# Transformer block with masked cross-attention, second attention and ternary feed-forward

A Trainium2 kernel in raw Bass, and a series of changes to it. Each change is traced through the code, then its result is given.

The kernel walks 16 batches, 15 in a `Fori` loop and one unrolled after it, and in each streams a 1601-row context through four tiles in two alternating buffers. ScalarE writes a high part `c_hi` and VectorE the remainder `c_lo`, and TensorE forms key and value projections from three products of the parts. In a batch, each key or value projection or transposed probability block is a numbered fill of PSUM bank 4, 5 or 6, emptied by ScalarE or VectorE as `ring` assigns; a key fill is read by both. Scores, softmax, transposes and the weighted sum over values run for eight head pairs, with `probT` held in four rotating buffers. All order between engines comes from explicit counting semaphores such as `filled`, `emptied`, `hi_ready`, `lo_ready`, `pv_done` and `o_taken`.

## The inputs

The reference program's inputs, by name, type and shape:

~~~text
x: float32 [16, 64, 512]
ctx_1024: float32 [16, 1601, 512]
mask_1x1xSxS2_if1: int32 [1, 1, 64, 1601]
L0_xattn_w_q: float32 [512, 512]
L0_xattn_b_q: float32 [512]
L0_xattn_w_k: float32 [512, 512]
L0_xattn_b_k: float32 [512]
L0_xattn_w_v: float32 [512, 512]
L0_xattn_b_v: float32 [512]
L0_xattn_w_o: float32 [512, 512]
L0_xattn_b_o: float32 [512]
L0_attn_wq: float32 [512, 512]
L0_attn_bq: float32 [512]
L0_attn_wk: float32 [512, 512]
L0_attn_bk: float32 [512]
L0_attn_wv: float32 [512, 512]
L0_attn_bv: float32 [512]
L0_attn_wo: float32 [512, 512]
L0_attn_bo: float32 [512]
L0_attn_rot_cos: float32 [2048, 16]
L0_attn_rot_sin: float32 [2048, 16]
L0_ffn_w_gate: float32 [2048, 512]
L0_ffn_w_up: float32 [2048, 512]
L0_ffn_w_down: float32 [512, 2048]
~~~

## The kernel

This version passes the check below. Parts that the changes do not touch are left out, as marked.

~~~python
from contextlib import ExitStack
import numpy as np
import concourse.bass as bass
import concourse.mybir as mybir
P = 128
B, S, D = 16, 64, 512
H, DK = 16, 32
S2 = 1601
FF = 2048
NC = D // DK
FFN_W = FF * D // 128
KC = D // P
ROWS = B * S
RT = ROWS // P
G = D // P
PAIRS = H // 2
CH = -(-S2 // P)
S2P = S2 + S2 % 2
SB = 4
SW = -(-S2P // (2 * SB)) * 2
S2W = SB * SW
TILE_CHUNKS = [3, 3, 3, 4]
TILES = len(TILE_CHUNKS)
TILE_OFF = [P * sum(TILE_CHUNKS[:j]) for j in range(TILES)]
TILE_COLS = [min(S2P, TILE_OFF[j] + P * TILE_CHUNKS[j]) - TILE_OFF[j] for j in range(TILES)]
TILE_MAX = max(TILE_COLS)
TILE_C0 = [sum(TILE_CHUNKS[:j]) for j in range(TILES)]
LATE_V = range(TILE_C0[-1], CH)
EARLY_K = range(0, 2)
BANK = 512
BIG = 3.0e38
MASKED = 1.0e9
PADDED = 4.0e9
EPS = 1e-5
QSCALE = float(DK) ** -0.5
MAGIC = 1.5 * 2.0 ** 23
# ... lines 37 to 40 left out
ALU = mybir.AluOpType
ACT = mybir.ActivationFunctionType
AX = mybir.AxisListType
def chunk_rows(c):
    return min(P, S2 - P * c)
class Ring:
    def __init__(self, banks, engines):
        self.banks, self.engines = banks, engines
    def bank(self, n):
        return self.banks[n % len(self.banks)]
    def emptied(self, n):
        return sum(e == self.engines[n] for e in self.engines[:n + 1])
def batch_fills(last):
    out = []
    for j in range(TILES):
        if j:
            out += [("k", j, g) for g in range(G)]
        if j < TILES - 1:
            out += [("v", j, c) for c in range(TILE_C0[j], TILE_C0[j] + TILE_CHUNKS[j])]
    out += [("v", TILES - 1, c) for c in LATE_V[0:2]]
    for p in range(PAIRS - 1):
        out += [("v", TILES - 1, c) for c in LATE_V[p + 2:p + 3]]
        out += [("t", p, q) for q in range(4)]
    if not last:
        out += [("k", 0, g) for g in EARLY_K]
    out += [("t", PAIRS - 1, q) for q in range(4)]
    if not last:
        out += [("k", 0, g) for g in range(G) if g not in EARLY_K]
    return out
def build(nc, x, ctx, mask, xw_q, xb_q, xw_k, xb_k, xw_v, xb_v, xw_o, xb_o,
          aw_q, ab_q, aw_k, ab_k, aw_v, ab_v, aw_o, ab_o, rot_c, rot_s,
          w_gate, w_up, w_down, out):
    with ExitStack() as whole:
        def sem(name):
            return whole.enter_context(nc.semaphore(name))
        PS = whole.enter_context(nc.psum_tensor("PS", [P, 8, BANK], F32))
        base = -(-nc.sbuf_base // 32) * 32
        size = (nc.sbuf_usable_end - base) // 32 * 32
        whole.enter_context(nc.sbuf_tensor("slab", [P, size], mybir.dt.uint8))
        base = -(-base // 32) * 32
        class Area:
            def __init__(self, start, end=size):
                self.at, self.end = start, end
            def put(self, name, shape, dt=F32):
                n = int(np.prod(shape[1:])) * (2 if dt == BF16 else 4)
                t = nc.alloc_sbuf_tensor_at(name, shape, dt, offset=base + self.at)
                self.at += -(-n // 32) * 32
                assert self.at <= self.end, (name, self.at, self.end)
                return t
# ... lines 90 to 200 left out
        emptied = {"act": emptied_act, "dve": emptied_dve}
        SB0 = 0
        OB = 7
        PRE_FILLS = [("x", t) for t in range(RT)] + [("q", g, h) for g in range(G) for h in range(2)] \
            + [("k", 0, g) for g in range(G)]
        pre_ring = Ring([4, 5, 6], ["dve" if f[0] == "k" else "act" if n % 2 == 0 else "dve"
                                    for n, f in enumerate(PRE_FILLS)])
        body_fills = {last: batch_fills(last) for last in (False, True)}
        NF = len(body_fills[False])
        ring = Ring([4, 5, 6], ["dve" if f[0] == "k" else "act" if n % 2 == 0 else "dve"
                                for n, f in enumerate(body_fills[False])])
        NE = {e: ring.engines.count(e) for e in ("act", "dve")}
        PRE_E = {e: pre_ring.engines.count(e) for e in ("act", "dve")}
        PRE_F = len(PRE_FILLS)
        PRE_K, NK = G, TILES * G
        def wait_bank_free(pe, b, n):
            if n >= 3:
                prev, back = n - 3, 0
            else:
                prev, back = max(m for m in range(NF) if m % 3 == n), 1
            e = ring.engines[prev]
            pe.wait_ge(emptied[e], b * NE[e] + (PRE_E[e] + ring.emptied(prev) - back * NE[e]))
        def wait_fill_emptied(eng, b, n):
            e = ring.engines[n]
            eng.wait_ge(emptied[e], b * NE[e] + (PRE_E[e] + ring.emptied(n)))
        def wait_filled(eng, b, n):
            eng.wait_ge(filled, b * NF + (PRE_F + n + 1))
        def by_bank(t):
            return t[:, :].rearrange("p (n c) -> p n c", n=SB)
        def scores_of(p):
            return PS[:, SB0:SB0 + SB, 0:SW]
        def split_products(pe, psum, pairs):
            n = len(pairs)
            for i, (lh, ll, rh, rl) in enumerate(pairs):
                pe.matmul(psum, lh, rh, start=(i == 0), stop=False)
                pe.matmul(psum, lh, rl, start=False, stop=False)
                last = pe.matmul(psum, ll, rh, start=False, stop=(i == n - 1))
            return last
        def key_fill(pe, bank, j, g):
            cols = TILE_COLS[j]
            gs = slice(g * P, (g + 1) * P)
            return split_products(pe, PS[:, bank, 0:cols], [
                (wk_hi[:, k, gs], wk_lo[:, k, gs], c_hi[j % 2][:, k, 0:cols], c_lo[j % 2][:, k, 0:cols])
                for k in range(KC)])
        def value_fill(pe, bank, j, c):
            m = chunk_rows(c)
            cs = slice((c - TILE_C0[j]) * P, (c - TILE_C0[j]) * P + m)
            return split_products(pe, PS[0:m, bank, :], [
                (c_hi[j % 2][:, k, cs], c_lo[j % 2][:, k, cs], wv_hi[:, k, :], wv_lo[:, k, :])
                for k in range(KC)])
        def pe_batch(pe, b, last):
            fills = body_fills[last]
            at = {f: n for n, f in enumerate(fills)}
            def scores(p):
                if p == 0:
                    pe.wait_ge(qblk_ready, b + 1)
                    wait_fill_emptied(pe, b, at[("k", TILES - 1, G - 1)])
                pe.wait_ge(capped, b * PAIRS + (p + 1))
                for q in range(SB):
                    keys_of = slice(q * SW, (q + 1) * SW)
                    mm = split_products(pe, PS[:, SB0 + q, 0:SW], [
                        (qblk_hi[:, p, :], qblk_lo[:, p, :], kT_hi[:, p // 2, keys_of], kT_lo[:, p // 2, keys_of])])
                mm.then_inc(qk_done, 1)
            def turn(p):
                pe.wait_ge(prob_ready, b * PAIRS + (p + 1))
                for q in range(4):
                    n = at[("t", p, q)]
                    wait_bank_free(pe, b, n)
                    for c in range(4 * q, min(4 * q + 4, CH)):
                        m = chunk_rows(c)
                        mm = pe.transpose(PS[0:m, ring.bank(n), (c % 4) * P:(c % 4) * P + P],
                                          prob[p % 2][:, c * P:c * P + m], ident[:, :])
                    mm.then_inc(filled, 1)
            def weigh(g, half):
                if half == 0:
                    for q in range(4):
                        wait_fill_emptied(pe, b, at[("t", 2 * g + 1, q)])
                    pe.wait_ge(o_taken, b * G + (g + 1))
                for c in (range(0, 7), range(7, CH))[half]:
                    m = chunk_rows(c)
                    for i in range(2):
                        p = 2 * g + i
                        mm = pe.matmul(PS[64 * i:64 * i + 64, OB, 0:P],
                                       v_sb[0:m, c, 64 * p:64 * p + 64], probT[p % 4][0:m, c, :],
                                       start=(c == 0), stop=(c == CH - 1))
                if half == 1:
                    mm.then_inc(pv_done, 1)
            def keys(j, groups):
                for g in groups:
                    n = at[("k", j, g)]
                    wait_bank_free(pe, b, n)
                    key_fill(pe, ring.bank(n), j, g).then_inc(filled, 1)
            def values(j, chunks):
                for c in chunks:
                    n = at[("v", j, c)]
                    wait_bank_free(pe, b, n)
                    value_fill(pe, ring.bank(n), j, c).then_inc(filled, 1)
            for j in range(TILES):
                if j:
                    pe.wait_ge(hi_ready, b * TILES + (j + 1))
                    pe.wait_ge(lo_ready, b * TILES + (j + 1))
                    keys(j, range(G))
                if j < TILES - 1:
                    values(j, range(TILE_C0[j], TILE_C0[j] + TILE_CHUNKS[j]))
            values(TILES - 1, LATE_V[0:1])
            scores(0)
            values(TILES - 1, LATE_V[1:2])
            for p in range(1, PAIRS):
                scores(p)
                values(TILES - 1, LATE_V[p + 1:p + 2])
                if p >= 3:
                    weigh((p - 3) // 2, (p - 3) % 2)
                turn(p - 1)
            weigh(G - 2, 1)
            if not last:
                pe.wait_ge(hi_ready, b * TILES + (TILES + 1))
                pe.wait_ge(lo_ready, b * TILES + (TILES + 1))
                keys(0, EARLY_K)
            turn(PAIRS - 1)
            if not last:
                keys(0, range(EARLY_K[-1] + 1, G))
            weigh(G - 1, 0)
            weigh(G - 1, 1)
        def empty_key(eng_name, eng, src, j, g):
            cols = slice(TILE_OFF[j], TILE_OFF[j] + TILE_COLS[j])
            hi, lo = kT_hi[:, g, cols], kT_lo[:, g, cols]
            src = src[:, 0:TILE_COLS[j]]
            if eng_name == "act":
                return eng.activation(hi, src, ACT.Identity, bias=bk_col[:, g:g + 1])
            return eng.scalar_tensor_tensor(out=lo, in0=src, scalar=bk_col[:, g:g + 1], in1=hi.bitcast(F32),
                                            op0=ALU.add, op1=ALU.subtract)
        def copy(eng_name, eng, dst, src):
            if eng_name == "act":
                return eng.activation(dst, src, ACT.Copy)
            return eng.tensor_copy(dst, src)
        def fills_before_key(n):
            return sum(f[0] == "k" for f in body_fills[False][:n])
        def empty_fill(eng_name, eng, b, n, fill):
            kind, j, i = fill
            wait_filled(eng, b, n)
            if kind == "k":
                if j == 0:
                    eng.wait_ge(qk_done, b * PAIRS + PAIRS)
                key = PRE_K + 1 + fills_before_key(n)
                if eng_name == "act":
                    empty_key(eng_name, eng, PS[:, ring.bank(n), :], j, i).then_inc(key_hi_ready, 1)
                    return
                eng.wait_ge(key_hi_ready, b * NK + key)
                ins = empty_key(eng_name, eng, PS[:, ring.bank(n), :], j, i)
            elif kind == "v":
                if j == 0:
                    eng.wait_ge(pv_done, b * G + 1)
                m = chunk_rows(i)
                ins = copy(eng_name, eng, v_sb[0:m, i, :], PS[0:m, ring.bank(n), :])
            else:
                if j >= 4:
                    eng.wait_ge(pv_done, b * G + j // 2)
                else:
                    eng.wait_ge(pv_done, b * G + 1)
                if i < 3:
                    dst = probT[j % 4][:, 4 * i:4 * i + 4, :].rearrange("p c n -> p (c n)")
                    src = PS[:, ring.bank(n), :]
                else:
                    m = chunk_rows(CH - 1)
                    dst, src = probT[j % 4][0:m, CH - 1, :], PS[0:m, ring.bank(n), 0:P]
                ins = copy(eng_name, eng, dst, src)
            ins.then_inc(emptied[eng_name], 1)
        def side_batch(eng_name, eng, b, last):
            fills = body_fills[last]
            at = {f: n for n, f in enumerate(fills)}
            value_fills = [("v", TILES - 1, c) for c in LATE_V]
            def empty(which):
                for n, f in enumerate(fills):
                    if (ring.engines[n] == eng_name or f[0] == "k") and which(f):
                        empty_fill(eng_name, eng, b, n, f)
            def split(j):
                jj, nb = j % TILES, j // TILES
                cols = TILE_COLS[jj]
                hi = c_hi[jj % 2][:, :, 0:cols]
                eng.wait_ge(tile_done_fill(b, j - 2)[0], tile_done_fill(b, j - 2)[1])
                if eng_name == "act":
                    eng.wait_ge(c_loaded[jj % 2], b * (16 * TILES // 2) + 16 * (nb * TILES // 2 + jj // 2 + 1))
                    eng.activation(hi, c_raw[jj % 2][:, :, 0:cols], ACT.Copy).then_inc(hi_ready, 1)
                else:
                    eng.wait_ge(hi_ready, b * TILES + (j + 1))
                    eng.tensor_tensor(c_lo[jj % 2][:, :, 0:cols], c_raw[jj % 2][:, :, 0:cols],
                                      hi.bitcast(F32), ALU.subtract).then_inc(lo_ready, 1)
            def tile_done_fill(b, j):
                n = at[("v", j, TILE_C0[j] + TILE_CHUNKS[j] - 1)]
                return filled, b * NF + (PRE_F + n + 1)
            def soften(p):
                if eng_name == "dve":
                    eng.wait_ge(qk_done, b * PAIRS + (p + 1))
                    if p >= 2:
                        wait_filled(eng, b, at[("t", p - 2, 3)])
                    eng.memset(tick[:, :], 0.0)
                    eng.tensor_tensor_reduce(by_bank(prob[p % 2]), scores_of(p), by_bank(nmask), 1.0, BIG,
                                             ALU.add, ALU.min, nmax[:, p % 2:p % 2 + 1]).then_inc(capped, 1)
                else:
                    eng.wait_ge(capped, b * PAIRS + (p + 2))
                    eng.activation(prob[p % 2][:, :], prob[p % 2][:, :], ACT.Exp, scale=-1.0,
                                   bias=nmax[:, p % 2:p % 2 + 1],
                                   accum_out=rsum[:, p % 2:p % 2 + 1]).then_inc(exp_done, 1)
            def normalise(p):
                if eng_name == "dve":
                    eng.wait_ge(exp_done, b * PAIRS + (p + 1))
                    eng.reciprocal(rinv[:, p % 2:p % 2 + 1], rsum[:, p % 2:p % 2 + 1]).then_inc(rinv_ready, 1)
                    eng.wait_ge(rinv_ready, b * PAIRS + (p + 1))
                    eng.tensor_scalar(prob[p % 2][:, :], prob[p % 2][:, :], rinv[:, p % 2:p % 2 + 1], None,
                                      ALU.mult).then_inc(prob_ready, 1)
            def take_output(g):
                if eng_name == "act":
                    eng.wait_ge(pv_done, b * G + (g + 2))
                    for i in range(4):
                        r = slice(32 * i, 32 * i + 32)
                        ins = eng.activation(featT[r, g, bass.ds(b * S, S)],
                                             PS[r, OB, 64 * (i % 2):64 * (i % 2) + 64],
                                             ACT.Identity, bias=bv_col[r, g:g + 1])
                    ins.then_inc(o_taken, 1)
            empty(lambda f: f[0] == "v" and f[1] == 0)
            for j in range(1, TILES - 1):
                empty(lambda f, j=j: f[0] == "k" and f[1] == j)
                empty(lambda f, j=j: f == ("v", j, TILE_C0[j]))
                split(j + 1)
                empty(lambda f, j=j: f[0] == "v" and f[1] == j and f[2] > TILE_C0[j])
            empty(lambda f: f[0] == "k" and f[1] == TILES - 1)
            empty(lambda f: f in value_fills[0:1])
            soften(0)
            empty(lambda f: f in value_fills[1:2])
            normalise(0)
            for p in range(1, PAIRS):
                soften(p)
                empty(lambda f, p=p: f in value_fills[p + 1:p + 2])
                empty(lambda f, p=p: f[0] == "t" and f[1] == p - 1)
                normalise(p)
                if p == 5 and not last:
                    split(TILES)
                if p >= 4 and p % 2 == 0:
                    take_output((p - 4) // 2)
            take_output(G - 2)
            if not last:
                empty(lambda f: f[0] == "k" and f[1] == 0 and f[2] in EARLY_K)
            empty(lambda f: f[0] == "t" and f[1] == PAIRS - 1)
            if not last:
                empty(lambda f: f[0] == "k" and f[1] == 0 and f[2] not in EARLY_K)
                split(TILES + 1)
                if eng_name == "dve":
                    spread_q(eng, b + 1, b * 2 + 2)
            take_output(G - 1)
# ... lines 450 to 453 left out
            def block(t, i):
                return t[32 * i:32 * i + 32, :, :].rearrange("p (g t) c -> p g t c", t=2)[
                    :, :, i // 2, 64 * (i % 2):64 * (i % 2) + 64]
# ... lines 457 to 466 left out
        def load_tile(sp, b, j):
            cols = TILE_COLS[j]
            src = ctx[b, :, :, TILE_OFF[j]:TILE_OFF[j] + cols] if isinstance(b, int) else \
                ctx[bass.ds(b, 1), :, :, TILE_OFF[j]:TILE_OFF[j] + cols].rearrange("o p k c -> p (o k) c")
            sp.dma_start(c_raw[j % 2][:, :, 0:cols], src).then_inc(c_loaded[j % 2], 16)
        def empty_pre(name, eng, n, f):
            src = PS[:, pre_ring.bank(n), :]
# ... lines 474 to 485 left out
            else:
# ... lines 487 to 491 left out
                ins = empty_key(name, eng, src, 0, f[2])
            ins.then_inc(emptied[name], 1)
        def layernorm_stats(dve, src, loaded, value, stat, mv, r, step, sqrt_sem, sqrt_value, base):
            n = [base]
            def link(ins):
                n[0] += 1
                ins.then_inc(step, 1)
# ... lines 499 to 542 left out
        SMALL_LOADS = [(bias_rep["xo"], xb_o), (bias_rep["v"], ab_v), (bias_rep["o"], ab_o), (bq_c, ab_q),
                       (bk_c, ab_k), (rc, rot_c), (rs, rot_s)]
        SMALLS = len(SMALL_LOADS)
        v_scratch = nc.dram_tensor("v_scratch", [ROWS, D], F32).ap()
        SUM_STEPS, TOTAL_STEPS, SCALE_STEPS = [0, 5, 10], [1, 6, 11], [1, 6, 11]
        WEIGHT_STEPS, CLAMP_STEPS = [2, 7, 12], [2, 7, 12]
# ... lines 549 to 562 left out
        V_READ = (B - 1) * NF + PRE_F + 1 + body_fills[True].index(("v", TILES - 1, CH - 1))
        K_READ = (B - 1) * NF + PRE_F + 1 + body_fills[True].index(("k", TILES - 1, G - 1))
        STEPS = 2 * PAIRS
        def pe_tail(pe):
            def ring_wait(r, em, n):
                if n >= len(r.banks):
                    prev = n - len(r.banks)
                    pe.wait_ge(em[r.engines[prev]], r.emptied(prev))
            def chunks4(psum, lhs, rhs):
                for k in range(KC):
                    mm = pe.matmul(psum, lhs(k), rhs(k), start=(k == 0), stop=(k == KC - 1))
                return mm
            pe.wait_ge(o_taken, B * G + 1)
            for n, (kind, t, _) in enumerate(FILLS2):
# ... lines 577 to 587 left out
                elif kind == "v":
                    if t == 0:
                        pe.wait_ge(aw_loaded["v"], 16)
                        pe.wait_ge(emptied2["act"], ring2.emptied(at2[("h", RT - 1)]))
                    mm = chunks4(bank, lambda k: featT[:, k, rows], lambda k: aw["v"][:, k, :])
                else:
# ... lines 594 to 603 left out
                mm.then_inc(filled2, 1)
            pe.wait_ge(emptied2["act"], ring2.engines.count("act"))
            pe.wait_ge(emptied2["dve"], ring2.engines.count("dve"))
            for st in range(STEPS + 2):
                if st < STEPS:
# ... lines 609 to 709 left out
            def scale_weights(i, raw):
                act.wait_ge(wmean_step, 2 * i + 2)
                for q in range(4):
                    part = slice(q * FF, (q + 1) * FF)
                    act.activation(raw[:, part], raw[:, part], ACT.Copy, scale=wscale[:, i:i + 1],
                                   bias=MAGIC).then_inc(w_scaled, 1)
# ... lines 716 to 764 left out
            def total(i):
                pool.wait_ge(wsum_ready, i + 1)
                pool.partition_all_reduce(wtot[:, i:i + 1], wsum[:, i:i + 1], P,
                                          bass.bass_isa.ReduceOp.add).then_inc(wtot_ready, 1)
# ... lines 769 to 781 left out
        def dve_tail(dve):
# ... lines 783 to 816 left out
            def weigh_up(i, raw):
                dve.wait_ge(raw_loaded[i], 16)
                dve.tensor_reduce(wsum[:, i:i + 1], raw[:, :], AX.X, ALU.add,
                                  apply_absolute_value=True).then_inc(wsum_ready, 1)
            def weight_scale(i):
                dve.wait_ge(wtot_ready, i + 1)
                dve.tensor_scalar(wmean[:, i:i + 1], wtot[:, i:i + 1], 1.0 / (FF * D), 1e-5, ALU.mult,
                                  ALU.max).then_inc(wmean_step, 1)
                dve.wait_ge(wmean_step, 2 * i + 1)
                dve.reciprocal(wscale[:, i:i + 1], wmean[:, i:i + 1]).then_inc(wmean_step, 1)
            def clamp_weights(i, raw):
                for q in range(4):
                    part = slice(q * FF, (q + 1) * FF)
                    dve.wait_ge(w_scaled, 4 * i + q + 1)
                    dve.tensor_scalar(raw[:, part], raw[:, part], MAGIC + 1.0, MAGIC - 1.0, ALU.min,
                                      ALU.max).then_inc(w_clamped, 1)
            def ternary(i, raw, tern):
                dve.wait_ge(w_clamped, 4 * i + 4)
                dve.tensor_scalar(tern[:, :], raw[:, :], -MAGIC, None, ALU.add).then_inc(tern_ready, 1)
            def take_outputs(r):
                u, half = divmod(r, 2)
                dve.wait_ge(pv2_done, 4 * r + 4)
                dve.wait_ge(rl2_ready, 4 * r + 4)
                for j in range(4):
                    for i in range(2):
                        rows = slice(64 * i, 64 * i + 64)
                        o = h_sb[rows, 2 * j + u, half * 256:half * 256 + 256].rearrange("p (h d) -> p h d", d=DK)
                        src = PS[rows, j, :].rearrange("p (h i d) -> p h i d", i=2, d=DK)[:, :, i, :]
                        w = rl2[rows, u, 8 * half:8 * half + 8, j].unsqueeze(2).to_broadcast([64, 8, DK])
                        ins = dve.tensor_tensor(o, src, w, ALU.mult)
                ins.then_inc(o2_taken, 1)
            for st in range(STEPS + 1):
                if st < STEPS:
                    bank = PS[:, 4 + st % 2, :].rearrange("p (a k) -> p a k", k=S)
                    dve.wait_ge(s2_done, st + 1)
                    dve.tensor_reduce(m2[:, st % 2, :], bank, AX.X, ALU.max).then_inc(max2_ready, 1)
                    dve.wait_ge(max2_ready, st + 1)
                    if st >= 2:
                        dve.wait_ge(turned2, st - 1)
                    dve.tensor_tensor(p2[st % 2][:, :, :], bank,
                                      m2[:, st % 2, :].unsqueeze(2).to_broadcast([P, 8, S]),
                                      ALU.subtract).then_inc(shifted2, 1)
                if st >= 1:
                    t = st - 1
                    u, hp = divmod(t, PAIRS)
                    dve.wait_ge(exp2_done, t + 1)
                    dve.tensor_reduce(l2[:, t % 2, :], p2[t % 2][:, :, :], AX.X, ALU.add).then_inc(sum2_ready, 1)
                    dve.wait_ge(sum2_ready, t + 1)
                    dve.reciprocal(rl2[:, u, 2 * hp:2 * hp + 2, :].rearrange("p h j -> p (h j)"),
# ... lines 866 to 882 left out
            for n, (kind, t, e) in enumerate(FILLS3):
                src = PS[:, ring3.bank(n), :]
                if kind == "x" and t == 0:
                    layernorm_stats(dve, x_res, emptied3["dve"], RT, st2, mv2, r2, ln3_step, ln3_sqrt, 1, 0)
                    for i in range(RT):
                        dve.tensor_scalar(h_sb[:, i, :], x_res[:, i, :], mv2[:, i, 0:1], r2[4][:, i:i + 1],
                                          ALU.subtract, ALU.mult).then_inc(h3_ready, 1)
                    dve.wait_ge(h3_ready, RT)
                    dve.tensor_reduce(am[:, :], h_sb[:, :, :], AX.X, ALU.max,
                                      apply_absolute_value=True).then_inc(quant_step, 1)
                    dve.wait_ge(quant_step, 1)
                    dve.tensor_scalar(am[:, :], am[:, :], 1e-5, None, ALU.max).then_inc(quant_step, 1)
                    dve.wait_ge(quant_step, 2)
                    dve.reciprocal(qs[:, :], am[:, :]).then_inc(quant_step, 1)
                    dve.tensor_scalar(dq[:, :], am[:, :], 1.0 / 127.0, None, ALU.mult).then_inc(quant_step, 1)
                    dve.wait_ge(quant_step, 4)
                    dve.tensor_scalar(qs[:, :], qs[:, :], 127.0, None, ALU.mult).then_inc(quant_step, 1)
                    dve.tensor_scalar(dq_gate[:, :], dq[:, :], wmean[:, 0:1], None, ALU.mult).then_inc(quant_step, 1)
                    dve.tensor_scalar(dq_up[:, :], dq[:, :], wmean[:, 1:2], None, ALU.mult).then_inc(quant_step, 1)
                    dve.wait_ge(quant_step, 7)
                    for i in range(RT):
                        if i >= 2:
                            dve.wait_ge(filled3, at3[("x", i - 2)] + 1)
                        dve.tensor_scalar(q_tmp[i % 2][:, :], h_sb[:, i, :], qs[:, i:i + 1], MAGIC, ALU.mult,
                                          ALU.add).then_inc(rounded, 1)
                        dve.wait_ge(rounded, i + 1)
                        dve.tensor_scalar(hq[i % 2][:, :], q_tmp[i % 2][:, :], -MAGIC, 127.0, ALU.add,
# ... lines 910 to 912 left out
                if kind == "z":
                    dve.wait_ge(o_added, t + 1)
                    dve.wait_ge(filled3, n + 1)
                    dve.tensor_tensor(x_res[:, t, :], src, x_res[:, t, :], ALU.add).then_inc(emptied3["dve"], 1)
                elif kind == "up":
                    t, i = t
                    g = gated[t % 2][:, i * BANK:(i + 1) * BANK]
                    dve.wait_ge(emptied3["act"], ring3.emptied(at3[("gate", (t, i))]))
                    dve.wait_ge(filled3, n + 1)
                    dve.scalar_tensor_tensor(out=g, in0=src, scalar=dq_up[:, t:t + 1], in1=g, op0=ALU.mult,
                                             op1=ALU.mult).then_inc(emptied3["dve"], 1)
                    if i == FF // BANK - 1:
                        row = gated[t % 2][:, :]
                        dve.wait_ge(emptied3["dve"], ring3.emptied(n))
                        dve.tensor_reduce(am2[:, t:t + 1], row, AX.X, ALU.max,
                                          apply_absolute_value=True).then_inc(gquant_step, 1)
                        dve.wait_ge(gquant_step, 4 * t + 1)
                        dve.tensor_scalar(am2[:, t:t + 1], am2[:, t:t + 1], 1e-5, None, ALU.max).then_inc(gquant_step, 1)
                        dve.wait_ge(gquant_step, 4 * t + 2)
                        dve.reciprocal(qs2[:, t:t + 1], am2[:, t:t + 1]).then_inc(gquant_step, 1)
                        dve.tensor_scalar(dq2[:, t:t + 1], am2[:, t:t + 1], wmean[:, 2:3], 1.0 / 127.0, ALU.mult,
                                          ALU.mult).then_inc(gquant_step, 1)
                        dve.wait_ge(gquant_step, 4 * t + 4)
                        dve.tensor_scalar(qs2[:, t:t + 1], qs2[:, t:t + 1], 127.0, None, ALU.mult).then_inc(grounded, 1)
                        dve.wait_ge(grounded, 2 * t + 1)
                        dve.tensor_scalar(row, row, qs2[:, t:t + 1], MAGIC, ALU.mult, ALU.add).then_inc(grounded, 1)
                        dve.wait_ge(grounded, 2 * t + 2)
                        if t >= 2:
# ... lines 941 to 943 left out
                else:
                    dve.wait_ge(filled3, n + 1)
                    dve.scalar_tensor_tensor(out=x_res[:, t, :], in0=src, scalar=dq2[:, t:t + 1],
                                             in1=x_res[:, t, :], op0=ALU.mult, op1=ALU.add).then_inc(emptied3["dve"], 1)
        def sync_tail(sp):
            sp.wait_ge(filled, K_READ)
# ... lines 950 to 959 left out
            for t in range(RT):
                sp.wait_ge(emptied2["dve"], ring2.emptied(at2[("v", t)]))
                sp.dma_start(v_rows[t], vst[t % 2][:, :]).then_inc(v_stored[t % 2], 16)
            for i in range(2):
# ... lines 964 to 966 left out
            for jj in range(2):
                for par in range(2):
                    sp.dma_start(v2[64 * par:64 * par + 64, jj, :, :, :].rearrange("p b h d -> p (b h) d"),
                                 v_keys[jj, par]).then_inc(v2_loaded, 16)
            sp.wait_ge(filled2, len(FILLS2))
            sp.dma_start(raw_up[:, :], w_up).then_inc(raw_loaded[1], 16)
# ... lines 973 to 975 left out
            for t in range(RT):
                sp.wait_ge(emptied3["dve"], ring3.emptied(at3[("down", t)]))
                sp.dma_start(out_rows[t], x_res[:, t, :]).then_inc(stored, 16)
            sp.wait_ge(stored, 16 * RT)
        block = whole.enter_context(nc.Block())
        @block.sync
        def _(sp):
# ... lines 983 to 989 left out
            for half in range(2):
                sp.dma_start(nmask[64 * half:64 * half + 64, 0:S2].bitcast(I32), mask).then_inc(mask_loaded, 16)
            load_tile(sp, 0, 1)
            sp.wait_ge(w_lo_ready, 1)
            sp.wait_ge(w_hi_ready, 1)
            sp.dma_start(w_raw[0][:, :, :], xw_q).then_inc(w_loaded[0], 16)
            def batch(b, last):
                fills = body_fills[last]
                for j in range(2, TILES if last else TILES + 2):
                    end = fills.index(("v", j - 2, TILE_C0[j - 2] + TILE_CHUNKS[j - 2] - 1))
                    sp.wait_ge(filled, b * NF + (PRE_F + end + 1))
                    load_tile(sp, b + j // TILES, j % TILES)
            with sp.Fori(0, B - 1) as b:
# ... lines 1003 to 1006 left out
        def _(pool):
            pool.memset(ident[:, :], 0.0).then_inc(ident_zero, 1)
            pool.wait_ge(ident_zero, 1)
            pool.affine_select(out=ident[:, :], in_=ident[:, :], compare_op=ALU.not_equal, fill=1.0,
                               base=0, pattern=[[-1, P]], channel_multiplier=1).then_inc(consts_ready, 1)
            pool.memset(any_rep[:, :], 1.0).then_inc(ones_ready, 1)
            pool.memset(qblk_hi[:, :, :].bitcast(F32), 0.0)
            pool.memset(qblk_lo[:, :, :].bitcast(F32), 0.0).then_inc(qblk_zero, 1)
            pool.memset(kT_hi[:, :, S2P:S2W].bitcast(F32), 0.0)
            pool.memset(kT_lo[:, :, S2P:S2W].bitcast(F32), 0.0)
            pool.memset(nmask[:, S2:S2W], PADDED).then_inc(pads_ready, 1)
            pool_tail(pool)
        @block.scalar
        def _(act):
            def w_high(i, dst):
                act.wait_ge(w_loaded[i], 16)
                act.activation(dst[:, :, :], w_raw[i][:, :, :], ACT.Copy).then_inc(w_hi_ready, 1)
            def first_tile(j):
                act.wait_ge(c_loaded[j], 16)
                act.activation(c_hi[j][:, :, 0:TILE_COLS[j]], c_raw[j][:, :, 0:TILE_COLS[j]],
                               ACT.Copy).then_inc(hi_ready, 1)
            w_high(0, wk_hi)
            first_tile(0)
            w_high(1, wv_hi)
            act.wait_ge(ln_step, RT + 2)
            act.activation(rt_[1][:, :], rt_[0][:, :], ACT.Sqrt).then_inc(ln_sqrt, 1)
            first_tile(1)
            for n, f in enumerate(PRE_FILLS):
                if pre_ring.engines[n] == "act" or f[0] == "k":
                    empty_pre("act", act, n, f)
            act.wait_ge(pv_done, 1)
            act.activation(row_on[:, :], PS[:, OB, 0:S], ACT.Copy).then_inc(o_taken, 1)
            with act.Fori(0, B - 1) as b:
                side_batch("act", act, b, False)
            side_batch("act", act, B - 1, True)
            act_tail(act)
        @block.vector
        def _(dve):
            def w_low(i, dst, hi):
                dve.wait_ge(w_hi_ready, i + 1)
                dve.tensor_tensor(dst[:, :, :], w_raw[i][:, :, :], hi[:, :, :].bitcast(F32),
                                  ALU.subtract).then_inc(w_lo_ready, 1)
            def first_tile(j):
                dve.wait_ge(hi_ready, j + 1)
                dve.tensor_tensor(c_lo[j][:, :, 0:TILE_COLS[j]], c_raw[j][:, :, 0:TILE_COLS[j]],
                                  c_hi[j][:, :, 0:TILE_COLS[j]].bitcast(F32), ALU.subtract).then_inc(lo_ready, 1)
            w_low(0, wk_lo, wk_hi)
            first_tile(0)
            w_low(1, wv_lo, wv_hi)
            layernorm_stats(dve, x_n, x_loaded, 16, stat, mv, rt_, ln_step, ln_sqrt, 1, 0)
            for t in range(RT):
                dve.tensor_scalar(x_n[:, t, :], x_n[:, t, :], mv[:, t, 0:1], rt_[4][:, t:t + 1],
                                  ALU.subtract, ALU.mult).then_inc(x_normed, 1)
            first_tile(1)
            dve.wait_ge(small_loaded, 48)
            dve.tensor_scalar(bq_neg[:, :], bq_col[:, :], -QSCALE, None, ALU.mult).then_inc(bias_ready, 1)
            dve.wait_ge(mask_loaded, 32)
            dve.tensor_scalar(nmask[:, 0:S2], nmask[:, 0:S2].bitcast(I32), 0.0, MASKED, ALU.is_equal,
# ... lines 1065 to 1067 left out
            dve.wait_ge(mask_step, 2)
            dve.tensor_scalar(any_key[:, :], any_key[:, :], 0.0, None, ALU.is_equal).then_inc(mask_step, 1)
            dve.wait_ge(mask_step, 3)
            dve.wait_ge(ones_ready, 1)
            dve.tensor_scalar(any_rep[:, :], any_rep[:, :], any_key[:, 0:1], None, ALU.mult).then_inc(capped, 1)
            for n, f in enumerate(PRE_FILLS):
                if pre_ring.engines[n] == "dve":
                    empty_pre("dve", dve, n, f)
            dve.wait_ge(qblk_zero, 1)
            dve.wait_ge(pads_ready, 1)
            dve.wait_ge(emptied_act, PRE_E["act"])
            dve.wait_ge(emptied_dve, PRE_E["dve"])
            dve.wait_ge(o_taken, 1)
            spread_q(dve, 0, 0)
# ... lines 1082 to 1086 left out
        def _(pe):
            pe.wait_ge(consts_ready, 1)
            for n, f in enumerate(PRE_FILLS):
                if n >= 3:
                    e = pre_ring.engines[n - 3]
                    pe.wait_ge(emptied[e], pre_ring.emptied(n - 3))
                bank = pre_ring.bank(n)
                if f[0] == "x":
# ... lines 1095 to 1103 left out
                        pe.wait_ge(emptied_act, RT // 2)
                        pe.wait_ge(emptied_dve, RT // 2)
                    for k in range(KC):
                        mm = pe.matmul(PS[:, bank, :], w_raw[0][:, k, g * P:(g + 1) * P],
                                       x_nT[:, k, h * BANK:(h + 1) * BANK], start=(k == 0), stop=(k == KC - 1))
                    mm.then_inc(filled, 1)
                else:
                    pe.wait_ge(w_hi_ready, 1)
                    pe.wait_ge(w_lo_ready, 1)
                    pe.wait_ge(hi_ready, 1)
                    pe.wait_ge(lo_ready, 1)
                    key_fill(pe, bank, 0, f[2]).then_inc(filled, 1)
            pe.wait_ge(capped, 1)
            pe.matmul(PS[:, OB, 0:S], any_rep[0:S, :], ident[0:S, 0:S], start=True, stop=True).then_inc(pv_done, 1)
            pe.wait_ge(w_hi_ready, 2)
            pe.wait_ge(w_lo_ready, 2)
            pe.wait_ge(emptied_act, PRE_E["act"])
            pe.wait_ge(emptied_dve, PRE_E["dve"])
            with pe.Fori(0, B - 1) as b:
                pe_batch(pe, b, False)
            pe_batch(pe, B - 1, True)
            pe_tail(pe)
def kernel(**inputs):
# ... lines 1127 to 1129 left out
    def columns(w, k):
        return np.ascontiguousarray(w.T.reshape(k, P, w.shape[0]).transpose(1, 0, 2))
    def by_group(v):
        return np.ascontiguousarray(v.reshape(G, P).T)
    def by_chunk(v):
        return np.ascontiguousarray(np.tile(v.reshape(NC, DK).T, (4, 1)))
    def rows(v):
        return np.ascontiguousarray(np.broadcast_to(v, (P, D)))
    def rotary(r):
        return np.ascontiguousarray(np.tile(np.repeat(r[S], 2), 4).reshape(P, 1))
# ... lines 1140 to 1159 left out
    args = [nc.dram_tensor("in_" + n, v.shape, mybir.dt.from_np(v.dtype), kind="ExternalInput").ap()
            for n, v in laid.items()]
    out = nc.dram_tensor("out_rows", (ROWS, D), F32, kind="ExternalOutput").ap()
# ... lines 1163 to 1166 left out
~~~

## The check

Each version is built for the chip and then run in the instruction-level simulator with its race detector on. The run must end, and the outputs must be finite and agree with the reference within bounds. A version can fail by a data race (a PSUM bank conflict among them), a semaphore race, a deadlock, NaN or inf, wrong values, a read of memory that it has not written, or a refusal by the build. The simulator fills memory that was never written with NaN and refuses most reads of bytes that still belong to an earlier tile.

## Change 1, to the kernel above

~~~diff
--- before.py
+++ after.py
@@ -297,8 +297,8 @@
                     value_fill(pe, ring.bank(n), j, c).then_inc(filled, 1)
             for j in range(TILES):
                 if j:
-                    pe.wait_ge(hi_ready, b * TILES + (j + 1))
-                    pe.wait_ge(lo_ready, b * TILES + (j + 1))
+                    pe.wait_ge(hi_ready, b * 2 * TILES + 2 * (j + 1))
+                    pe.wait_ge(lo_ready, b * 2 * TILES + 2 * (j + 1))
                     keys(j, range(G))
                 if j < TILES - 1:
                     values(j, range(TILE_C0[j], TILE_C0[j] + TILE_CHUNKS[j]))
@@ -313,8 +313,8 @@
                 turn(p - 1)
             weigh(G - 2, 1)
             if not last:
-                pe.wait_ge(hi_ready, b * TILES + (TILES + 1))
-                pe.wait_ge(lo_ready, b * TILES + (TILES + 1))
+                pe.wait_ge(hi_ready, b * 2 * TILES + 2 * (TILES + 1))
+                pe.wait_ge(lo_ready, b * 2 * TILES + 2 * (TILES + 1))
                 keys(0, EARLY_K)
             turn(PAIRS - 1)
             if not last:
@@ -373,17 +373,22 @@
                 for n, f in enumerate(fills):
                     if (ring.engines[n] == eng_name or f[0] == "k") and which(f):
                         empty_fill(eng_name, eng, b, n, f)
-            def split(j):
+            def split(j, half=None):
+                if half is None:
+                    split(j, 0)
+                    split(j, 1)
+                    return
+                ks = slice(half * KC // 2, (half + 1) * KC // 2)
                 jj, nb = j % TILES, j // TILES
                 cols = TILE_COLS[jj]
-                hi = c_hi[jj % 2][:, :, 0:cols]
+                hi = c_hi[jj % 2][:, ks, 0:cols]
                 eng.wait_ge(tile_done_fill(b, j - 2)[0], tile_done_fill(b, j - 2)[1])
                 if eng_name == "act":
                     eng.wait_ge(c_loaded[jj % 2], b * (16 * TILES // 2) + 16 * (nb * TILES // 2 + jj // 2 + 1))
-                    eng.activation(hi, c_raw[jj % 2][:, :, 0:cols], ACT.Copy).then_inc(hi_ready, 1)
+                    eng.activation(hi, c_raw[jj % 2][:, ks, 0:cols], ACT.Copy).then_inc(hi_ready, 1)
                 else:
-                    eng.wait_ge(hi_ready, b * TILES + (j + 1))
-                    eng.tensor_tensor(c_lo[jj % 2][:, :, 0:cols], c_raw[jj % 2][:, :, 0:cols],
+                    eng.wait_ge(hi_ready, b * 2 * TILES + (2 * j + half + 1))
+                    eng.tensor_tensor(c_lo[jj % 2][:, ks, 0:cols], c_raw[jj % 2][:, ks, 0:cols],
                                       hi.bitcast(F32), ALU.subtract).then_inc(lo_ready, 1)
             def tile_done_fill(b, j):
                 n = at[("v", j, TILE_C0[j] + TILE_CHUNKS[j] - 1)]
@@ -1024,7 +1029,7 @@
             def first_tile(j):
                 act.wait_ge(c_loaded[j], 16)
                 act.activation(c_hi[j][:, :, 0:TILE_COLS[j]], c_raw[j][:, :, 0:TILE_COLS[j]],
-                               ACT.Copy).then_inc(hi_ready, 1)
+                               ACT.Copy).then_inc(hi_ready, 2)
             w_high(0, wk_hi)
             first_tile(0)
             w_high(1, wv_hi)
@@ -1047,9 +1052,9 @@
                 dve.tensor_tensor(dst[:, :, :], w_raw[i][:, :, :], hi[:, :, :].bitcast(F32),
                                   ALU.subtract).then_inc(w_lo_ready, 1)
             def first_tile(j):
-                dve.wait_ge(hi_ready, j + 1)
+                dve.wait_ge(hi_ready, 2 * j + 2)
                 dve.tensor_tensor(c_lo[j][:, :, 0:TILE_COLS[j]], c_raw[j][:, :, 0:TILE_COLS[j]],
-                                  c_hi[j][:, :, 0:TILE_COLS[j]].bitcast(F32), ALU.subtract).then_inc(lo_ready, 1)
+                                  c_hi[j][:, :, 0:TILE_COLS[j]].bitcast(F32), ALU.subtract).then_inc(lo_ready, 2)
             w_low(0, wk_lo, wk_hi)
             first_tile(0)
             w_low(1, wv_lo, wv_hi)
@@ -1110,8 +1115,8 @@
                 else:
                     pe.wait_ge(w_hi_ready, 1)
                     pe.wait_ge(w_lo_ready, 1)
-                    pe.wait_ge(hi_ready, 1)
-                    pe.wait_ge(lo_ready, 1)
+                    pe.wait_ge(hi_ready, 2)
+                    pe.wait_ge(lo_ready, 2)
                     key_fill(pe, bank, 0, f[2]).then_inc(filled, 1)
             pe.wait_ge(capped, 1)
             pe.matmul(PS[:, OB, 0:S], any_rep[0:S, :], ident[0:S, 0:S], start=True, stop=True).then_inc(pv_done, 1)
~~~

The change makes `split` convert each context tile in two halves along `KC`, so that `hi_ready` and `lo_ready` advance by two per tile, and rescales their waits. Two things are to be checked: whether every printed wait on `hi_ready` and `lo_ready` counts two steps per tile in every batch, and whether each `c_lo` half is computed only after its own `c_hi` half is written.

`first_tile(0)` and `first_tile(1)` add 2 each, so `hi_ready` and `lo_ready` enter the loop at 4. `TILES` is 4, and a looping batch calls `split` for j = 2, 3, 4 and 5, two single steps each, which adds 8. Batch b starts at 8b + 4. The PE asks for 8b + 4, 8b + 6 and 8b + 8 at tiles 1, 2 and 3, and for 8b + 10 before `keys(0, EARLY_K)`, the end of `split(4)`. `split(5)` ends at 8b + 12, which is tile 1's demand in batch b + 1. The last batch stops at 8b + 8 and asks for no more. The prologue's 2 and `2 * j + 2` fit too.

ScalarE increments `hi_ready` on the instruction that writes a half, reaching 8b + 2j + 1 and then 8b + 2j + 2. VectorE waits for `b * 2 * TILES + (2 * j + half + 1)`, the same two numbers, before its `tensor_tensor` on the same `ks`, which is 0:2 or 2:4. Both engines first wait for tile j - 2's last value fill, so neither half overwrites data still being read.

Verdict: it passes the check.

Result: the version passed the check.

## Change 2, on top of change 1

~~~diff
--- before.py
+++ after.py
@@ -207,8 +207,8 @@
                                     for n, f in enumerate(PRE_FILLS)])
         body_fills = {last: batch_fills(last) for last in (False, True)}
         NF = len(body_fills[False])
-        ring = Ring([4, 5, 6], ["dve" if f[0] == "k" else "act" if n % 2 == 0 else "dve"
-                                for n, f in enumerate(body_fills[False])])
+        ring = Ring([4, 5, 6], ["dve" if f[0] == "k" or (f[0] == "t" and f[2] == 0) or (f[0] == "v" and f[2] % 2 == 0)
+                                else "act" for f in body_fills[False]])
         NE = {e: ring.engines.count(e) for e in ("act", "dve")}
         PRE_E = {e: pre_ring.engines.count(e) for e in ("act", "dve")}
         PRE_F = len(PRE_FILLS)
@@ -273,7 +273,7 @@
                     mm.then_inc(filled, 1)
             def weigh(g, half):
                 if half == 0:
-                    for q in range(4):
+                    for q in (0, 3):
                         wait_fill_emptied(pe, b, at[("t", 2 * g + 1, q)])
                     pe.wait_ge(o_taken, b * G + (g + 1))
                 for c in (range(0, 7), range(7, CH))[half]:
@@ -308,9 +308,11 @@
             for p in range(1, PAIRS):
                 scores(p)
                 values(TILES - 1, LATE_V[p + 1:p + 2])
-                if p >= 3:
-                    weigh((p - 3) // 2, (p - 3) % 2)
+                if p >= 3 and p % 2 == 0:
+                    weigh((p - 3) // 2, 1)
                 turn(p - 1)
+                if p >= 3 and p % 2 == 1:
+                    weigh((p - 3) // 2, 0)
             weigh(G - 2, 1)
             if not last:
                 pe.wait_ge(hi_ready, b * 2 * TILES + 2 * (TILES + 1))
@@ -438,8 +440,8 @@
                 empty(lambda f, p=p: f in value_fills[p + 1:p + 2])
                 empty(lambda f, p=p: f[0] == "t" and f[1] == p - 1)
                 normalise(p)
-                if p == 5 and not last:
-                    split(TILES)
+                if p in (3, 5) and not last:
+                    split(TILES, (p - 3) // 2)
                 if p >= 4 and p % 2 == 0:
                     take_output((p - 4) // 2)
             take_output(G - 2)
~~~

The change assigns `ring` engines by fill kind, cuts the waits in `weigh` to q = 0 and 3, moves its first half after `turn`, and spreads `split(TILES)` over two steps. Two things are to be checked: whether those two waits cover all four `probT` copies in every batch, the last included, and whether `split(TILES, 0)` writes `c_hi[0]` and `c_lo[0]` only after their last reads.

`ring` is built from `body_fills[False]`, 61 fills in which ("k", 0, 0) and ("k", 0, 1) hold indices 53 and 54 and turn 7 holds 55 to 58. In a looping batch turn 7 goes to VectorE for q = 0 and ScalarE for q = 1, 2, 3, so `for q in (0, 3):` covers it.

The last batch uses `body_fills[True]`, which lacks those keys, so turn 7 sits at 53 to 56 while `ring.engines` is unchanged. Those entries read dve, dve, dve, act: VectorE now empties q = 0, 1 and 2. `weigh(3, 0)` waits for VectorE only through index 53, and `turn(7)`'s final bank wait also asks only for 53. VectorE's next copy, q = 1, fills chunks 4 to 7 of `probT[3]`, and `range(0, 7)` reads chunk 4 with nothing ordering the two. The q = 2 copy is equally uncovered, but its chunks 8 to 11 are read later, in `weigh(3, 1)`.

`split(TILES, 0)` waits on `filled` for ("v", 2, 8), index 16, tile 2's final read of buffer 0, so that place holds. The kernel races in `weigh(3, 0)`.

Verdict: it fails with a data race.

Result: the version failed with a data race.

~~~text
RaceCondition: Single-core race (core 0)
READ(probT3_83) without proper synchronization with prior op WRITE(probT3_83) which is DVE instruction #1468, but this READ is only synchronized with DVE instructions through #1467.
Prior Instruction I-1972 : DVE TensorCopy wait:S[pv_done]>=63 out=[dt.float32@probT3_83_set+512:[[1664, 128], [1, 512]]] in=[dt.float32@PS_set+2048:[[4096, 128], [1, 512]]]  update:S[emptied_dve]++1
Current Instruction I-4437 :  PE Matmult out=[dt.float32@PS_set+265728:[[4096, 64], [1, 128]]] in=[dt.float32@probT3_83_set+512:[[1664, 128], [1, 128]], dt.float32@v_sb_64_set+2496:[[6656, 128], [1, 64]]] start_tensor_calc=False stop_tensor_calc=False tile_size=(128, 64) tile_position=(0, 64) 
~~~

## Change 3, on top of change 1

~~~diff
--- before.py
+++ after.py
@@ -313,8 +313,8 @@
                 turn(p - 1)
             weigh(G - 2, 1)
             if not last:
-                pe.wait_ge(hi_ready, b * 2 * TILES + 2 * (TILES + 1))
-                pe.wait_ge(lo_ready, b * 2 * TILES + 2 * (TILES + 1))
+                pe.wait_ge(hi_ready, b * TILES + (TILES + 1))
+                pe.wait_ge(lo_ready, b * TILES + (TILES + 1))
                 keys(0, EARLY_K)
             turn(PAIRS - 1)
             if not last:
@@ -438,8 +438,8 @@
                 empty(lambda f, p=p: f in value_fills[p + 1:p + 2])
                 empty(lambda f, p=p: f[0] == "t" and f[1] == p - 1)
                 normalise(p)
-                if p == 5 and not last:
-                    split(TILES)
+                if p in (3, 5) and not last:
+                    split(TILES, (p - 3) // 2)
                 if p >= 4 and p % 2 == 0:
                     take_output((p - 4) // 2)
             take_output(G - 2)
~~~

The change runs the two halves of `split(TILES)` at steps 3 and 5 and sets the waits before `keys(0, EARLY_K)` to one count per tile. Two things are to be checked: whether both halves of `c_hi[0]` and `c_lo[0]` are complete when `keys(0, EARLY_K)` reads them, and whether `split(TILES, 0)` overwrites those buffers only after tile 2's last reads.

The new waits ask for 4b + 5, while each looping batch adds 8, and the PE has already waited for 8b + 8 at tile 3. They therefore order nothing, and the order must come from elsewhere. VectorE's `split(4, 1)` runs at the end of step 5, after waiting for `hi_ready` at 8b + 10, which counts both ScalarE halves. Its `soften(6)` and the `capped` increment come behind both `c_lo` halves on VectorE. The Trainium skill's PSUM page calls that queue strict FIFO. The PE waits in `scores(7)` for `capped` at 8b + 8; one prologue increment is included, so that is `soften(6)`. `scores(7)` precedes `keys(0, EARLY_K)`, so all four halves are written.

`split(4, 0)` writes buffer 0, which tile 2 used. On both engines it waits on `filled` through index 16, ("v", 2, 8). Tile 2's keys are fills 10 to 13 and its values 14 to 16, and matmuls complete in program order, so every PE read is over. VectorE's own read of tile 2's `c_hi[0]` ended before the `lo_ready` count of 8b + 6 that admitted `keys(2, range(G))`.

Verdict: it passes the check.

Result: the version passed the check.

## Change 4, on top of change 1

~~~diff
--- before.py
+++ after.py
@@ -438,8 +438,8 @@
                 empty(lambda f, p=p: f in value_fills[p + 1:p + 2])
                 empty(lambda f, p=p: f[0] == "t" and f[1] == p - 1)
                 normalise(p)
-                if p == 5 and not last:
-                    split(TILES)
+                if p in (3, 5) and not last:
+                    split(TILES, (p - 3) // 2)
                 if p >= 4 and p % 2 == 0:
                     take_output((p - 4) // 2)
             take_output(G - 2)
@@ -1115,8 +1115,8 @@
                 else:
                     pe.wait_ge(w_hi_ready, 1)
                     pe.wait_ge(w_lo_ready, 1)
-                    pe.wait_ge(hi_ready, 2)
-                    pe.wait_ge(lo_ready, 2)
+                    pe.wait_ge(hi_ready, 1)
+                    pe.wait_ge(lo_ready, 1)
                     key_fill(pe, bank, 0, f[2]).then_inc(filled, 1)
             pe.wait_ge(capped, 1)
             pe.matmul(PS[:, OB, 0:S], any_rep[0:S, :], ident[0:S, 0:S], start=True, stop=True).then_inc(pv_done, 1)
~~~

The change runs the two halves of `split(TILES)` at steps 3 and 5 and lowers the waits before the first `key_fill` calls from 2 to 1. Two things are to be checked: whether `hi_ready` and `lo_ready` at 1 imply that `first_tile(0)` has written its whole tile, and whether `split(TILES, 0)` overwrites `c_hi[0]` and `c_lo[0]` only after their last reads.

ScalarE's first increment of `hi_ready` sits on the single `activation` of `first_tile(0)`, which writes all four `KC` slices and carries `then_inc(hi_ready, 2)`. `lo_ready` is first raised by VectorE's single `tensor_tensor` in `first_tile(0)`, also by 2. The Trainium skill's PSUM page states that engine-attached updates fire on instruction completion. Each semaphore leaves 0 only once its whole tile is written, so a wait for 1 admits the PE at the same event as a wait for 2. VectorE still waits for `2 * j + 2`, hence reads a finished `c_hi[0]`.

`split(4, 0)`, now at step 3, targets buffer 0, last used by tile 2. Both engines wait on `filled` for ("v", 2, 8), fill 16 of the batch. The PE issues tile 2's keys (10 to 13) and values (14 to 16) in that order, after waiting for VectorE's `lo_ready` at 8b + 6, and matmuls complete in program order, so no read of buffer 0 is left. The halves bring the counts to 8b + 9 and 8b + 10, and the PE's wait before `keys(0, EARLY_K)` asks for 8b + 10, so the earlier start exposes no unfinished half.

Verdict: it passes the check.

Result: the version passed the check.

## Change 5, on top of change 1

~~~diff
--- before.py
+++ after.py
@@ -207,20 +207,24 @@
                                     for n, f in enumerate(PRE_FILLS)])
         body_fills = {last: batch_fills(last) for last in (False, True)}
         NF = len(body_fills[False])
-        ring = Ring([4, 5, 6], ["dve" if f[0] == "k" else "act" if n % 2 == 0 else "dve"
-                                for n, f in enumerate(body_fills[False])])
+        def by_dve(f):
+            return f[0] == "k" or (f[0] == "t" and f[2] == 0) or (f[0] == "v" and f[2] % 2 == 0)
+        rings = {last: Ring([4, 5, 6], ["dve" if by_dve(f) else "act" for f in body_fills[last]])
+                 for last in (False, True)}
+        ring = rings[False]
         NE = {e: ring.engines.count(e) for e in ("act", "dve")}
         PRE_E = {e: pre_ring.engines.count(e) for e in ("act", "dve")}
         PRE_F = len(PRE_FILLS)
         PRE_K, NK = G, TILES * G
-        def wait_bank_free(pe, b, n):
+        def wait_bank_free(pe, ring, b, n):
             if n >= 3:
-                prev, back = n - 3, 0
-            else:
-                prev, back = max(m for m in range(NF) if m % 3 == n), 1
-            e = ring.engines[prev]
-            pe.wait_ge(emptied[e], b * NE[e] + (PRE_E[e] + ring.emptied(prev) - back * NE[e]))
-        def wait_fill_emptied(eng, b, n):
+                wait_fill_emptied(pe, ring, b, n - 3)
+                return
+            before = rings[False]
+            prev = max(m for m in range(NF) if m % 3 == n)
+            e = before.engines[prev]
+            pe.wait_ge(emptied[e], b * NE[e] + (PRE_E[e] + before.emptied(prev) - NE[e]))
+        def wait_fill_emptied(eng, ring, b, n):
             e = ring.engines[n]
             eng.wait_ge(emptied[e], b * NE[e] + (PRE_E[e] + ring.emptied(n)))
         def wait_filled(eng, b, n):
@@ -249,12 +253,12 @@
                 (c_hi[j % 2][:, k, cs], c_lo[j % 2][:, k, cs], wv_hi[:, k, :], wv_lo[:, k, :])
                 for k in range(KC)])
         def pe_batch(pe, b, last):
-            fills = body_fills[last]
+            fills, ring = body_fills[last], rings[last]
             at = {f: n for n, f in enumerate(fills)}
             def scores(p):
                 if p == 0:
                     pe.wait_ge(qblk_ready, b + 1)
-                    wait_fill_emptied(pe, b, at[("k", TILES - 1, G - 1)])
+                    wait_fill_emptied(pe, ring, b, at[("k", TILES - 1, G - 1)])
                 pe.wait_ge(capped, b * PAIRS + (p + 1))
                 for q in range(SB):
                     keys_of = slice(q * SW, (q + 1) * SW)
@@ -265,7 +269,7 @@
                 pe.wait_ge(prob_ready, b * PAIRS + (p + 1))
                 for q in range(4):
                     n = at[("t", p, q)]
-                    wait_bank_free(pe, b, n)
+                    wait_bank_free(pe, ring, b, n)
                     for c in range(4 * q, min(4 * q + 4, CH)):
                         m = chunk_rows(c)
                         mm = pe.transpose(PS[0:m, ring.bank(n), (c % 4) * P:(c % 4) * P + P],
@@ -273,8 +277,8 @@
                     mm.then_inc(filled, 1)
             def weigh(g, half):
                 if half == 0:
-                    for q in range(4):
-                        wait_fill_emptied(pe, b, at[("t", 2 * g + 1, q)])
+                    for q in (0, 3):
+                        wait_fill_emptied(pe, ring, b, at[("t", 2 * g + 1, q)])
                     pe.wait_ge(o_taken, b * G + (g + 1))
                 for c in (range(0, 7), range(7, CH))[half]:
                     m = chunk_rows(c)
@@ -288,12 +292,12 @@
             def keys(j, groups):
                 for g in groups:
                     n = at[("k", j, g)]
-                    wait_bank_free(pe, b, n)
+                    wait_bank_free(pe, ring, b, n)
                     key_fill(pe, ring.bank(n), j, g).then_inc(filled, 1)
             def values(j, chunks):
                 for c in chunks:
                     n = at[("v", j, c)]
-                    wait_bank_free(pe, b, n)
+                    wait_bank_free(pe, ring, b, n)
                     value_fill(pe, ring.bank(n), j, c).then_inc(filled, 1)
             for j in range(TILES):
                 if j:
@@ -308,9 +312,11 @@
             for p in range(1, PAIRS):
                 scores(p)
                 values(TILES - 1, LATE_V[p + 1:p + 2])
-                if p >= 3:
-                    weigh((p - 3) // 2, (p - 3) % 2)
+                if p >= 3 and p % 2 == 0:
+                    weigh((p - 3) // 2, 1)
                 turn(p - 1)
+                if p >= 3 and p % 2 == 1:
+                    weigh((p - 3) // 2, 0)
             weigh(G - 2, 1)
             if not last:
                 pe.wait_ge(hi_ready, b * 2 * TILES + 2 * (TILES + 1))
@@ -335,7 +341,7 @@
             return eng.tensor_copy(dst, src)
         def fills_before_key(n):
             return sum(f[0] == "k" for f in body_fills[False][:n])
-        def empty_fill(eng_name, eng, b, n, fill):
+        def empty_fill(eng_name, eng, ring, b, n, fill):
             kind, j, i = fill
             wait_filled(eng, b, n)
             if kind == "k":
@@ -366,13 +372,13 @@
                 ins = copy(eng_name, eng, dst, src)
             ins.then_inc(emptied[eng_name], 1)
         def side_batch(eng_name, eng, b, last):
-            fills = body_fills[last]
+            fills, ring = body_fills[last], rings[last]
             at = {f: n for n, f in enumerate(fills)}
             value_fills = [("v", TILES - 1, c) for c in LATE_V]
             def empty(which):
                 for n, f in enumerate(fills):
                     if (ring.engines[n] == eng_name or f[0] == "k") and which(f):
-                        empty_fill(eng_name, eng, b, n, f)
+                        empty_fill(eng_name, eng, ring, b, n, f)
             def split(j, half=None):
                 if half is None:
                     split(j, 0)
@@ -438,8 +444,8 @@
                 empty(lambda f, p=p: f in value_fills[p + 1:p + 2])
                 empty(lambda f, p=p: f[0] == "t" and f[1] == p - 1)
                 normalise(p)
-                if p == 5 and not last:
-                    split(TILES)
+                if p in (3, 5) and not last:
+                    split(TILES, (p - 3) // 2)
                 if p >= 4 and p % 2 == 0:
                     take_output((p - 4) // 2)
             take_output(G - 2)
~~~

The change builds a `Ring` for each fill list with engines chosen by fill kind, cuts the waits in `weigh` to q = 0 and 3, and moves half of `weigh` and of `split(TILES)`. Two things are to be checked: whether those two waits cover all four `probT` copies in every batch, and whether `wait_bank_free` names the right engine and `emptied` count across batch boundaries.

`by_dve` gives VectorE q = 0 of every turn and leaves q = 1, 2, 3 to ScalarE. `rings[last]` applies it to each list itself: turn 7 is at 55 to 58 in the looping list and at 53 to 56 in the last one, and both read dve, act, act, act. `pe_batch` and `side_batch` pick the same ring. `emptied` counts are cumulative per engine, and each engine empties in list order. The count for q = 0 of turn 2g + 1 therefore includes VectorE's copy for turn 2g, and the count for q = 3 includes ScalarE's q = 1 and 2 and its share of turn 2g. All the copies are covered.

With three banks, fill n reuses the bank of n - 3, and for n of 3 or more the wait names that fill in the batch's own ring. For n = 0, 1, 2 the earlier tenants are 60, 58 and 59 of a 61-fill batch. For b of 1 or more the predecessor is a looping batch, so `rings[False]` is right, and the count is `PRE_E` + (b - 1) × `NE` + `before.emptied(prev)`. At b = 0 this is at most `PRE_E`, already awaited before the loop.

Verdict: it passes the check.

Result: the version passed the check.
